# A change to a kernel

A Trainium2 kernel in raw Bass. Each change is traced through the code before it is run; then its result is given, and at the end why.

## The inputs

From the reference program:

~~~python
kernel_name = 'mk_sandwich_d1_jaxref_r8_6006b4'
~~~

The reference program's inputs, by name, type and shape:

~~~text
L0_attn_x: float32 [8, 256, 128]
L0_attn_qkv_w: float32 [384, 128]
L0_attn_out_w: float32 [128, 128]
L0_attn_hex_w: float32 [6, 128]
L0_attn_hamming_lambda_logit: float32 []
L0_attn_q6_w: float32 [6, 128]
L0_attn_transforms: float32 [7, 6, 6]
L0_attn_transform_weights: float32 [16, 7]
L0_attn_scale_logit: float32 []
L0_attn_sips_alpha: float32 [1]
L0_attn_sips_beta: float32 [1]
L0_ffn_Wqkv: float32 [6, 128, 3072]
L0_ffn_q_scale: float32 [6, 64]
L0_ffn_k_scale: float32 [6, 64]
L0_ffn_Wo: float32 [6, 1024, 128]
L0_ffn_ln_g: float32 [6, 128]
L0_ffn_ln_b: float32 [6, 128]
L0_ffn_W1: float32 [6, 128, 682]
L0_ffn_b1: float32 [6, 682]
L0_ffn_W2: float32 [6, 341, 128]
L0_ffn_b2: float32 [6, 128]
~~~

## The kernel

This version passes the check below. Parts that the changes do not touch are left out, as marked.

~~~python
from contextlib import ExitStack
import numpy as np
import concourse.bass as bass
from concourse import mybir
F32 = mybir.dt.float32
F32R = mybir.dt.float32r
BF16 = mybir.dt.bfloat16
I32 = mybir.dt.int32
ALU = mybir.AluOpType
ACT = mybir.ActivationFunctionType
AX = mybir.AxisListType
P = 128
B, T, D = 8, 256, 128
NT = B * T // P
TT = T // P
# ... lines 16 to 24 left out
DEPTH, H, HD, WIN = 6, 16, 64, 32
# ... lines 26 to 33 left out
UW = 512
UH = UW // HD
UNITS = tuple((i, j) for half in range(2) for j in (half, 2 + half) for i in range(TT))
NUN = len(UNITS)
RING = 4
NV = 2 * TT
NO = 4
GN = 4
NG = H // GN
# ... lines 43 to 46 left out
NEWTON = 3
RSQRT_STEPS = 2 + 3 * NEWTON
UP = 1
NORM_FLOOR = 1e-24
class Steps:
    def __init__(self, eng, s):
        self.eng, self.s, self.before, self.here = eng, s, 0, 0
    def body(self, before):
        self.before, self.here = before, 0
    def then_wait(self, ins, apart=None):
        self.here += 1
        ins.then_inc(self.s, 1)
        if apart is None:
            self.eng.wait_ge(self.s, self.before + self.here)
        else:
            wait_apart(self.eng, apart, self.s, self.before + self.here)
def wait_apart(eng, up, s, count):
    count = count if isinstance(count, int) else eng.to_reg(count)
    eng.wait_ge(up, 1)
    eng.wait_ge(s, count)
def rsqrt(nc, step, v, t, y, ready=None):
    step.then_wait(nc.vector.tensor_scalar(y.bitcast(I32), v.bitcast(I32), 1, None, ALU.logical_shift_right))
    step.then_wait(nc.vector.tensor_scalar(y.bitcast(I32), y.bitcast(I32), -1.0, float(RSQRT_MAGIC), ALU.mult, ALU.add))
    for k in range(NEWTON):
        step.then_wait(nc.vector.tensor_tensor(t, v, y, ALU.mult))
        step.then_wait(nc.vector.scalar_tensor_tensor(t, t, -0.5, y, ALU.mult, ALU.mult))
        last = nc.vector.scalar_tensor_tensor(y, t, 1.5, y, ALU.add, ALU.mult)
        if k < NEWTON - 1 or ready is None:
            step.then_wait(last)
        else:
            last.then_inc(ready, 1)
def token_norm(nc, dve, step, src, dst, stat, squared, squares_wanted, squares_ready, k):
    s, m, v, t, y = (stat[:, i, :] for i in range(5))
    step.then_wait(nc.vector.tensor_reduce(s, src, AX.X, ALU.add))
    step.then_wait(nc.vector.tensor_scalar(m, s, 1.0 / D, None, ALU.mult))
    nc.vector.tensor_tensor(dst, src, m.unsqueeze(2).to_broadcast([P, NT, D]), ALU.subtract).then_inc(squares_wanted, 1)
    dve.wait_ge(squares_ready, k)
    step.then_wait(nc.vector.tensor_reduce(s, squared, AX.X, ALU.add))
    step.then_wait(nc.vector.tensor_scalar(v, s, 1.0 / D, EPS, ALU.mult, ALU.add))
    rsqrt(nc, step, v, t, y)
    return y.unsqueeze(2).to_broadcast([P, NT, D])
def build_global(nc, x1, X, idf, idb, stage, x, g_qk, g_v, g_bits, g_out, g_tr, g_trw, g_scal, bit_eye, g_low, g_mask,
                 ident, w_qkv, w_loaded, scratch, inverses):
    ctx = ExitStack()
    with ctx:
        def sb(name, shape, dt=F32):
            return ctx.enter_context(nc.sbuf_tensor("g_" + name, shape, dt))
        def sem(name):
            return ctx.enter_context(nc.semaphore("g_" + name))
# ... lines 96 to 112 left out
        val = sb("val", [P, 2, 2 * TT, GH, 32])
# ... lines 114 to 116 left out
        nmx = sb("nmx", [P, NQ, 4, TT])
# ... lines 118 to 120 left out
        on = sb("on", [P, T])
# ... lines 122 to 135 left out
        x_loaded, id_loaded, w_in = sem("x_loaded"), sem("id_loaded"), sem("weights_loaded")
        dev_ready, squared, normed, step_s = sem("dev_ready"), sem("squared"), sem("normed"), sem("vector_step")
        xt_ready, xt_copied, cleared, w_split = sem("xT_ready"), sem("xT_copied"), sem("cleared"), sem("weights_split")
        half_tanh, tw_shifted, tw_exp, tw_ready = sem("half_tanh"), sem("tw_shifted"), sem("tw_exp"), sem("tw_ready")
        twT_ready, twT_copied, mixed, mix_ready, scal_ready = sem("twT_ready"), sem("twT_copied"), sem("mixed"), sem("mix_ready"), sem("scal_ready")
        mix_full, mix_high, pool_step = sem("mix_full"), sem("mix_high"), sem("pool_step")
        xs_ready, aux_ready, aux_high, aux_free = sem("xs_ready"), sem("aux_ready"), sem("aux_high"), sem("aux_free")
        bits_tanh, bits_high, bits_ready = sem("bits_tanh"), sem("bits_high"), sem("bits_ready")
        raw_ready, raw_tanh, scaled, add_ready, scored, exped = (
            sem("raw_ready"), sem("raw_tanh"), sem("scaled"), sem("addend_ready"), sem("scored"), sem("exped"))
        pT_ready, pT_copied, o_ready, o_copied = sem("pT_ready"), sem("pT_copied"), sem("o_ready"), sem("o_copied")
        o_stored, o_back, on_ready = sem("o_stored"), sem("o_back"), sem("on_ready")
        sums_back, sums_inverse, r_stored = sem("sums_back"), sem("sums_inverse"), sem("inverses_stored")
# ... lines 149 to 163 left out
        for p in range(NP):
            rest = projections(p + 1) if p + 1 < NP else []
            for Q in range(8 * p, 8 * p + 8):
                for at in "CAB":
                    if at == "C" and Q % 4 == 2 and Q >= OUT_LAG:
# ... lines 169 to 175 left out
            assert not rest
        for b in range((NQ - OUT_LAG + 3) // 4, B):
            place[4 * b + OUT_LAG, "C"] = len(order)
# ... lines 179 to 214 left out
        def _(pool):
            step = Steps(pool, pool_step)
            nc.gpsimd.memset(X[:, :, 0:1], 0.0)
            nc.gpsimd.memset(yf[0:KB, 0:2 * GC * P], 0.0).then_inc(cleared, 1)
            step.then_wait(nc.gpsimd.memset(val[:], 0.0))
            nc.gpsimd.memset(val[:, :, :, :, GD:GD + 1], 1.0).then_inc(cleared, 1)
# ... lines 221 to 224 left out
            step.then_wait(nc.gpsimd.tensor_copy(wqk_h[:], wqk_in))
            nc.gpsimd.tensor_tensor(wbits_l[:], wbits_in, wbits_h[:].bitcast(F32), ALU.subtract)
            nc.gpsimd.tensor_tensor(wqk_l[:], wqk_in, wqk_h[:].bitcast(F32), ALU.subtract).then_inc(w_split, 1)
            def split_x(p):
# ... lines 229 to 232 left out
                step.then_wait(nc.gpsimd.tensor_copy(xh[:, p % 2, :], src))
# ... lines 234 to 256 left out
        def _(act):
# ... lines 258 to 302 left out
            for Q in range(NQ + 2):
# ... lines 304 to 307 left out
                aux_step((Q, "C"))
                if Q < NQ:
                    tanh(Q, 1)
                aux_step((Q, "A"))
# ... lines 312 to 322 left out
        def _(dve):
# ... lines 324 to 328 left out
            step.then_wait(nc.vector.tensor_reduce(tw[:, 25:26], tw[:, 0:NTR], AX.X, ALU.max))
# ... lines 330 to 336 left out
            step.then_wait(nc.vector.reciprocal(tw[:, 26:27], tw[:, 24:25]))
# ... lines 338 to 342 left out
            dve.wait_ge(cleared, 1)
# ... lines 344 to 348 left out
            step.then_wait(last)
# ... lines 350 to 360 left out
            def project(k):
# ... lines 362 to 371 left out
                elif kind == "val":
                    dve.wait_ge(aux_ready, k + 1)
                    dve.wait_ge(cleared, 2)
                    if p >= 2:
                        dve.wait_ge(o_ready, 8 * (p - 1))
                    nc.vector.tensor_copy(val[:, p % 2, :, :, 0:GD], aux_bank(k).rearrange("p (t h d) -> p t h d", t=2 * TT, h=GH)).then_inc(aux_free, 1)
                elif kind == "out":
                    dve.wait_ge(aux_ready, k + 1)
                    nc.vector.tensor_copy(y[:, TT * p:TT * p + TT, :], aux[:, 0:T].rearrange("p (t d) -> p t d", t=TT)).then_inc(aux_free, 1)
# ... lines 381 to 387 left out
            def factor(Q, t):
# ... lines 389 to 393 left out
                nc.vector.scalar_tensor_tensor(diagonal, diagonal, scal[:, 7:8], mask[:].unsqueeze(1).to_broadcast([P, 4, P]),
                                               ALU.mult, ALU.add).then_inc(scaled, 1)
            def score(Q, t):
                dve.wait_ge(scaled, 2 * Q + t + 1)
# ... lines 398 to 409 left out
            for Q in range(NQ + OUT_LAG - 3):
# ... lines 411 to 413 left out
                aux_step((Q, "C"))
# ... lines 415 to 418 left out
                aux_step((Q, "A"))
# ... lines 420 to 432 left out
            step.then_wait(nc.vector.tensor_tensor(xin, xin, r, ALU.mult))
            step.then_wait(nc.vector.tensor_tensor(x1[:], x1[:], xin, ALU.add))
# ... lines 435 to 437 left out
        def _(pe):
# ... lines 439 to 450 left out
            def project(k):
# ... lines 452 to 462 left out
                elif kind == "val":
                    for t in range(2 * TT):
                        last = mm(bank[:, D * t:D * t + D], xnT[:, 4 * p + t, :], wv[:], start=True, stop=True)
                else:
                    pe.wait_ge(on_ready, p + 1)
                    for t in range(TT):
# ... lines 469 to 500 left out
            def weigh_values(Q):
# ... lines 502 to 504 left out
                s, t0 = Q // 8 % 2, TT * (Q // 4 % 2)
# ... lines 506 to 522 left out
            pe.wait_ge(w_split, 1)
            pe.wait_ge(xt_copied, 1)
            for k in range(FIRST):
                if k >= 3:
                    pe.wait_ge(aux_free, k - 2)
                if order[k][0] == "left":
                    pe.wait_ge(mix_ready, 1)
                project(k)
            pe.wait_ge(xt_copied, NT // 4)
            raw(0, 0)
            for Q in range(NQ + OUT_LAG - 3):
                if 2 <= Q < NQ + 2:
                    weigh_values(Q - 2)
                if Q < NQ:
                    addend(Q, 0)
                aux_step((Q, "C"))
                if Q < NQ:
                    raw(Q, 1)
                if 1 <= Q <= NQ:
                    transpose_probs(Q - 1, 0)
                aux_step((Q, "A"))
                if 1 <= Q <= NQ:
                    transpose_probs(Q - 1, 1)
                if Q < NQ:
                    addend(Q, 1)
                    if Q + 1 < NQ:
                        raw(Q + 1, 0)
                aux_step((Q, "B"))
            pe.wait_ge(normed, 2)
            to_features()
def build_layers(nc, x1, X, idf, idb, stage, w_loaded, w_qkv, qk_scale, w_o, ffn_par, w_1, w_2, rot, w_mask, out):
    ctx = ExitStack()
    with ctx:
        def sb(name, shape, dt=F32):
            return ctx.enter_context(nc.sbuf_tensor(name, shape, dt))
        def sem(name):
            return ctx.enter_context(nc.semaphore(name))
        wh = sb("wh", [P, 3 * INNER], F32R)
        wl = sb("wl", [P, 3 * INNER], F32R)
        wo = sb("wo", [P, QC, D])
        w1 = sb("w1", [P, 2 * FC, P])
        w2 = sb("w2", [P, FC, D])
        fpar = sb("fpar", [P, 3 + 2 * FC])
        qks = sb("qks", [P, DEPTH, 2, HD])
        rotb = sb("rotb", [P, 2, TT, 2, HD])
        rots = sb("rots", [P, 2, TT, 2, HD])
        xh = sb("xh", [P, WIN + T], F32R)
        xl = sb("xl", [P, WIN + T], F32R)
        sq = sb("sq", [P, RING, UW])
        cs = sb("cs", [P, RING, 2, UW])
        part = sb("part", [P, NUN, UW])
        nrm = sb("nrm", [P, 3, NUN * UH + TT])
        qT = sb("qT", [P, QC, T])
        kT = sb("kT", [P, QC, WIN + T])
        V = sb("V", [P, NU, H, VW])
        wmask = sb("wmask", [P, NB32 * KW], BF16)
        mx = sb("mx", [P, 2, NB32])
        pr = sb("pr", [P, 2, NB32 * KW])
        pT = sb("pT", [P, 2, NU, P])
        rden = sb("rden", [P, TT, GN])
        O = sb("O", [P, TT, H, HD])
        OT = sb("OT", [P, QC, T])
        xf = sb("xf", [P, T])
        dev = sb("dev", [P, T])
        dsq = sb("dsq", [P, T])
        dg = sb("dg", [P, TT, P])
# ... lines 589 to 594 stand in the diff
        stat = sb("stat", [P, 5, NT])
        rawb = ctx.enter_context(nc.psum_tensor("rawb", [P, 2, 512], F32))
        wide = ctx.enter_context(nc.psum_tensor("wide", [P, 2, 512], F32))
        scb = ctx.enter_context(nc.psum_tensor("scb", [P, 2, 512], F32))
        tb = ctx.enter_context(nc.psum_tensor("tb", [P, 2, 512], F32))
        const_in, wo_in, ffn_in = sem("constants_loaded"), sem("wo_loaded"), sem("ffn_weights_loaded")
        cleared, wmask_ready = sem("cleared"), sem("wmask_ready")
        v_step, p_step = sem("vector_step"), sem("pool_step")
# ... lines 603 to 609 stand in the diff
            sem("scores_ready"), sem("centered"), sem("exped"), sem("pT_ready"), sem("pT_copied"), sem("o_ready"), sem("o_read"))
        ot_ready, ot_copied, y_ready, xf_ready = sem("oT_ready"), sem("oT_copied"), sem("y_ready"), sem("xf_ready")
        mean_ready, dev_ready, dsq_ready, var_ready, dg_ready, rs_ready, xn_ready = (
            sem("mean_ready"), sem("dev_ready"), sem("dsq_ready"), sem("var_ready"), sem("diagonal_ready"), sem("rstd_ready"), sem("xn_ready"))
        h_ready, gelu_ready, hid_ready, y2_ready, x_updated = (
            sem("hidden_ready"), sem("gelu_ready"), sem("gated"), sem("ffn_ready"), sem("x_updated"))
        xt_ready, fdev_ready, fsquared, finished, stored = (
# ... lines 617 to 623 stand in the diff
        mask_in = partf[:, NUN * UW - NB32 * KW:NUN * UW]
        fdev = partf[:, 0:NT * D].rearrange("p (n d) -> p n d", d=D)
        fy = partf[:, NT * D:2 * NT * D].rearrange("p (n d) -> p n d", d=D)
        fsq = stage[:, 0:NT * D].rearrange("p (n d) -> p n d", d=D)
        def need(eng, s, count):
            if not isinstance(count, int) or count > 0:
                eng.wait_ge(s, count)
        def need_apart(eng, s, count):
            if not isinstance(count, int) or count > 0:
                wait_apart(eng, cleared, s, count)
        def layers_begun(n):
            return (n + B - 1) // B
        def layer_of(n):
            return n // B
        def walk_layers(eng, step):
            step(0, 0, True, False, False, False, first=0)
            step(1, 1, True, True, False, False)
            step(2, 2, True, True, True, False)
            with eng.Fori(3, B - 1) as b:
                step(b, b, True, True, True, True)
            step(B - 1, B - 1, True, True, True, True, following=1)
            with eng.Fori(1, DEPTH - 1) as l:
                step(l * B, 0, True, True, True, True, first=l)
                with eng.Fori(1, B - 1) as b:
                    step(l * B + b, b, True, True, True, True)
                step(l * B + B - 1, B - 1, True, True, True, True, following=l + 1)
            step(LAST - B, 0, True, True, True, True, first=DEPTH - 1)
            with eng.Fori(1, B) as b:
                step(LAST - B + b, b, True, True, True, True)
            step(LAST, 0, False, True, True, True)
            step(LAST + 1, 1, False, False, True, True)
            step(LAST + 2, 2, False, False, False, True)
        def walk(eng, top, step):
            top(0)
            step(0, 0, True, False, False, False)
            step(1, 1, True, True, False, False)
            step(2, 2, True, True, True, False)
            with eng.Fori(3, B) as b:
                step(b, b, True, True, True, True)
            with eng.Fori(1, DEPTH) as l:
                top(l)
                with eng.Fori(0, B) as b:
                    step(l * B + b, b, True, True, True, True)
            step(LAST, 0, False, True, True, True)
            step(LAST + 1, 1, False, False, True, True)
            step(LAST + 2, 2, False, False, False, True)
        block = ctx.enter_context(nc.Block())
        @block.sync
        def _(sp):
            sp.sem_inc(x_updated, B)
            sp.sem_inc(hid_ready, UP)
            for dst, src in ((rotb[:], rot), (qks[:], qk_scale), (mask_in, w_mask)):
                sp.dma_start(dst, src).then_inc(const_in, 16)
            def load_ffn(l):
                for dst, src in ((w1[:], w_1), (w2[:], w_2), (fpar[:], ffn_par)):
                    sp.dma_start(dst, src[l]).then_inc(ffn_in, 16)
            def layer(l, more):
                move_values(l * B)
                if more:
                    sp.wait_ge(w_low, sp.to_reg(WPARTS * (l + 1)))
                    sp.dma_start(stage[:], w_qkv[l + 1]).then_inc(w_loaded, 16)
                sp.wait_ge(y_ready, sp.to_reg(B * l))
                sp.dma_start(wo[:], w_o[l]).then_inc(wo_in, 16)
                move_values(l * B + 1)
                sp.wait_ge(x_updated, sp.to_reg(B + l * B))
                load_ffn(l)
                with sp.Fori(2, B) as b:
                    move_values(l * B + b)
            def move_values(n):
                sp.wait_ge(v_copied, sp.to_reg((n + 1) * NV))
                for dst, src in ((V[WIN:P, 0, :, :], V[0:P - WIN, 1, :, :]), (V[0:WIN, 2, :, :], V[P - WIN:P, 1, :, :]),
                                 (V[WIN:P, 2, :, :], V[0:P - WIN, 3, :, :])):
                    sp.dma_start(dst, src).then_inc(v_moved, 16)
            sp.dma_start(wo[:], w_o[0]).then_inc(wo_in, 16)
            load_ffn(0)
            sp.wait_ge(cleared, 1)
            move_values(0)
            sp.wait_ge(w_low, WPARTS)
            sp.dma_start(stage[:], w_qkv[1]).then_inc(w_loaded, 16)
            with sp.Fori(1, B) as b:
                move_values(b)
            with sp.Fori(1, DEPTH - 1) as l:
                layer(l, True)
            layer(DEPTH - 1, False)
        @block.gpsimd
        def _(pool):
# ... lines 710 to 715 stand in the diff
            nc.gpsimd.memset(kT[:, :, 0:WIN], 0.0)
            nc.gpsimd.memset(xh[:, 0:WIN].bitcast(F32), 0.0)
            nc.gpsimd.memset(xl[:, 0:WIN].bitcast(F32), 0.0).then_inc(cleared, 1)
            pool.wait_ge(cleared, 1)
            pool.wait_ge(const_in, 16 * CONSTS)
            nc.gpsimd.tensor_copy(wmask[:], mask_in).then_inc(wmask_ready, 1)
            pool.wait_ge(wmask_ready, 1)
            BODY = 1
            def prepare(n, b):
                step_p.body(n * BODY)
                wait_apart(pool, cleared, x_updated, n + 1)
                need_apart(pool, v_ready, n * NV)
                need_apart(pool, added, n * NUN)
                nc.gpsimd.tensor_copy(xh[0:64, WIN:WIN + T], X[0:64, b, 1:1 + T])
                step_p.then_wait(nc.gpsimd.tensor_copy(xh[64:P, WIN:WIN + T], X[64:P, b, 0:T]), cleared)
                nc.gpsimd.tensor_tensor(xl[0:64, WIN:WIN + T], X[0:64, b, 1:1 + T], xh[0:64, WIN:WIN + T].bitcast(F32), ALU.subtract)
                nc.gpsimd.tensor_tensor(xl[64:P, WIN:WIN + T], X[64:P, b, 0:T], xh[64:P, WIN:WIN + T].bitcast(F32),
                                        ALU.subtract).then_inc(xs_ready, 1)
                assert step_p.here == BODY
            def split_low(l, k):
                at = slice(UW * PARTS[k], UW * PARTS[k] + UW)
                pool.wait_ge(w_high, l * WPARTS + k + 1)
                nc.gpsimd.tensor_tensor(wl[:, at], stage[:, at], wh[:, at].bitcast(F32), ALU.subtract).then_inc(w_low, 1)
            def add_turned(n, u):
                pool.wait_ge(turned, n * NUN + u + 1)
                if u == 0:
                    pool.wait_ge(xs_ready, n + 1)
                need(pool, tq_ready, (n - 1) * NUN + u + 1)
                dst = part[:, u, :].rearrange("p (h s e) -> p h s e", s=2, e=HD // 2)
                c, s = (cs[:, u % RING, k, :].rearrange("p (h s e) -> p h s e", s=2, e=HD // 2) for k in range(2))
                nc.gpsimd.tensor_tensor(dst[:, :, 0, :], c[:, :, 0, :], s[:, :, 1, :], ALU.add)
                nc.gpsimd.tensor_tensor(dst[:, :, 1, :], c[:, :, 1, :], s[:, :, 0, :], ALU.add).then_inc(added, 1)
            def apply_norms(a, u, F):
                pool.wait_ge(root_ready, a + 1)
                pool.wait_ge(added, a * NUN + u + 1)
                if u == 0 and F:
                    pool.wait_ge(xs_ready, a + 2)
# ... lines 753 to 758 stand in the diff
                later = first is not None and not (isinstance(first, int) and first == 0)
                if F:
                    prepare(n, b)
                if isinstance(first, int) and first == 0:
                    pool.wait_ge(xs_ready, 1)
                    for k in range(WPARTS):
                        split_low(0, k)
                if A:
                    apply_norms(n-1, 0, F)
                    apply_norms(n-1, 1, F)
                    apply_norms(n-1, 2, F)
                    apply_norms(n-1, 3, F)
                    apply_norms(n-1, 4, F)
                if F:
                    add_turned(n, 0)
                if A:
                    apply_norms(n-1, 5, F)
                if F:
                    add_turned(n, 1)
                    add_turned(n, 2)
                if A:
                    apply_norms(n-1, 6, F)
                    apply_norms(n-1, 7, F)
                if F:
                    add_turned(n, 3)
                    add_turned(n, 4)
                if later:
                    for k in range(3, WPARTS):
                        split_low(first, k)
                if following is not None:
                    for k in range(3):
                        split_low(following, k)
                if F:
# ... lines 792 to 797 stand in the diff
            def top(l):
                pass
            def square(n, u):
                act.wait_ge(raw_ready, n * NUN + u + 1)
                if u % 2 == 0:
                    need(act, norm_done, n * (NUN // 2) + u // 2 - 1)
                nc.scalar.activation(sq[:, u % RING, :], rawb[:, u % 2, :], ACT.Square).then_inc(squared, 1)
            def copy_qk(a, u):
                i, j = UNITS[u]
                act.wait_ge(tq_ready, a * NUN + u + 1)
                if u == 0:
                    need(act, s_ready, a * NG)
                c0 = 4 * (j % 2)
                dst = qT[:, c0:c0 + 4, P * i:P * i + P] if j < 2 else kT[:, c0:c0 + 4, WIN + P * i:WIN + P * i + P]
                nc.scalar.activation(dst, wide[:, u % 2, :].rearrange("p (c t) -> p c t", c=4), ACT.Copy).then_inc(tq_copied, 1)
            def copy_values(n, j):
                if j == 0:
                    need(act, o_ready, n * NG)
                act.wait_ge(v_ready, n * NV + j + 1)
                half, i = j // TT, j % TT
                nc.scalar.activation(V[:, 2 * i + 1, 8 * half:8 * half + 8, 0:HD], scb[:, j % 2, :].rearrange("p (h d) -> p h d", d=HD),
                                     ACT.Copy).then_inc(v_copied, 1)
            def probs(a, g):
                act.wait_ge(centered, a * NG + g + 1)
                nc.scalar.activation(pr[:, g % 2, :], pr[:, g % 2, :], ACT.Exp, scale=QK_SCALE).then_inc(exped, 1)
            def copy_pT(a, g):
                act.wait_ge(pt_ready, a * NG + g + 1)
                need(act, o_ready, a * NG + g - 1)
                nc.scalar.activation(pT[:, g % 2, :, :], scb[:, g % 2, :].rearrange("p (u q) -> p u q", u=NU), ACT.Copy).then_inc(pt_copied, 1)
            def copy_oT(t, k):
                if k == 0:
                    need(act, y_ready, t)
                act.wait_ge(ot_ready, t * NO + k + 1)
                i, c = k % 2, 4 * (k // 2)
                nc.scalar.activation(OT[:, c:c + 4, P * i:P * i + P], wide[:, k % 2, :].rearrange("p (c q) -> p c q", c=4),
                                     ACT.Copy).then_inc(ot_copied, 1)
            def diagonals(r, n):
                act.wait_ge(root_ready, n)
                for i in range(TT):
                    last = nc.scalar.activation(dg[:, i, :], idf[:], ACT.Copy, scale=nrm[:, 2, NORMS + i:NORMS + i + 1])
                last.then_inc(dg_ready, 1)
            def split_high(l, k):
                if k == 0:
                    act.wait_ge(w_loaded, 16 * (l + 1))
                if not isinstance(l, int) or l > 0:
                    if k < 4:
                        act.wait_ge(raw_ready, l * B * NUN - NUN + 2 * k + 2)
                    else:
                        act.wait_ge(v_ready, l * B * NV - NV + 2 * (k - 4) + 2)
                at = slice(UW * PARTS[k], UW * PARTS[k] + UW)
                nc.scalar.activation(wh[:, at], stage[:, at], ACT.Copy).then_inc(w_high, 1)
            def align(t, bt):
                act.wait_ge(residual, t + 1)
                need(act, dev_ready, t)
                nc.scalar.activation(xf[0:64, :], X[0:64, bt, 1:1 + T], ACT.Copy)
                nc.scalar.activation(xf[64:P, :], X[64:P, bt, 0:T], ACT.Copy).then_inc(xf_ready, 1)
            def square_dev(t):
                act.wait_ge(dev_ready, t + 1)
                need(act, var_ready, t)
                nc.scalar.activation(dsq[:], dev[:], ACT.Square).then_inc(dsq_ready, 1)
            def gelu(r, j):
                if j == 0:
                    act.wait_ge(ffn_in, 16 * FFN_PARTS * layers_begun(r + 1))
                act.wait_ge(h_ready, r * FC + j + 1)
                act.wait_ge(hid_ready, UP + r * FC + max(j - 1, 0))
                nc.scalar.activation(gl[:, j % 2, :], tb[:, j % 2, 0:T], ACT.Gelu, bias=fpar[:, 3 + FC + j:4 + FC + j]).then_inc(gelu_ready, 1)
            def step(n, b, F, A, C, E, first=None, following=None):
# ... lines 865 to 868 left out
                later = first is not None and not (isinstance(first, int) and first == 0)
                bt = (b + B - 2) % B
                if C:
# ... lines 872 to 877 left out
                if A:
# ... lines 879 to 883 left out
                if A:
# ... lines 885 to 889 left out
                if A:
# ... lines 891 to 893 left out
                if A:
# ... lines 895 to 897 left out
                if A:
# ... lines 899 to 901 left out
                if C:
# ... lines 903 to 905 left out
                if A:
                    probs(a, 0)
                    copy_qk(a, 5)
                if F:
                    square(n, 3)
                if A:
                    copy_qk(a, 6)
                if F:
                    square(n, 4)
                if A:
                    copy_qk(a, 7)
                    probs(a, 1)
                    copy_pT(a, 0)
                if F:
                    square(n, 5)
                if A:
                    copy_pT(a, 1)
                if later:
                    split_high(first, 4)
                    split_high(first, 5)
                if following is not None:
                    for k in range(3):
                        split_high(following, k)
                if A:
                    probs(a, 2)
                if C:
                    square_dev(t)
                if A:
                    copy_pT(a, 2)
                    probs(a, 3)
                if F:
                    square(n, 6)
                if A:
                    copy_pT(a, 3)
                if F:
                    square(n, 7)
                    copy_values(n, 0)
                    copy_values(n, 1)
            walk_layers(act, step)
            act.wait_ge(fdev_ready, 1)
            nc.scalar.activation(fsq, fdev, ACT.Square).then_inc(fsquared, 1)
            act.wait_ge(finished, 1)
            act.dma_start(out.rearrange("(n p) d -> p n d", p=P), x1[:]).then_inc(stored, 16)
            act.wait_ge(stored, 16)
        @block.vector
        def _(dve):
            step_v = Steps(dve, v_step)
            A_BODY = 2 * NG
            E_BODY = 1
            a_step = sem("vector_attention_step")
            e_step = sem("vector_ffn_step")
            step_a, step_e = Steps(dve, a_step), Steps(dve, e_step)
            def scale_rotation(l, k):
                if k == 0:
                    dve.wait_ge(const_in, 16 * CONSTS)
                nc.vector.tensor_tensor(
                    rots[:, k, :, :, :].rearrange("p i c d -> p (i c) d"), rotb[:, k, :, :, :].rearrange("p i c d -> p (i c) d"),
                    qks[:, bass.ds(l, 1), k, :].to_broadcast([P, 2 * TT, HD]), ALU.mult).then_inc(rot_ready, 1)
                if k == 0:
                    dve.wait_ge(wmask_ready, 1)
                wait_apart(dve, cleared, rot_ready, 2 * l + k + 1)
            def rotate(n, u):
                i, j = UNITS[u]
                dve.wait_ge(squared, n * NUN + u + 1)
                need(dve, added, n * NUN + u + 1 - RING)
                dst = cs[:, u % RING, :, :].rearrange("p k (h d) -> p k h d", d=HD)
                src = rawb[:, u % 2, :].rearrange("p (h d) -> p h d", d=HD).unsqueeze(1).to_broadcast([P, 2, UH, HD])
# ... lines 973 to 994 stand in the diff
                s3 = scb[:, g % 2, :].rearrange("p (u k) -> p u k", u=NB32)
                step_a.then_wait(nc.vector.tensor_reduce(mx[:, g % 2, :], s3, AX.X, ALU.max))
                nc.vector.tensor_tensor(pr[:, g % 2, :].rearrange("p (u k) -> p u k", u=NB32), s3,
                                        mx[:, g % 2, :].unsqueeze(2).to_broadcast([P, NB32, KW]), ALU.subtract).then_inc(centered, 1)
            def take_o(a, g):
                dve.wait_ge(o_ready, a * NG + g + 1)
                if g == 0:
                    need(dve, ot_ready, a * NO)
                ov = wide[:, :, 0:GN * VW].rearrange("p i (h v) -> p i h v", h=GN)
                step_a.then_wait(nc.vector.reciprocal(rden[:].unsqueeze(3), ov[:, :, :, HD:VW]))
                nc.vector.tensor_tensor(O[:, :, GN * g:GN * g + GN, :], ov[:, :, :, 0:HD],
                                        rden[:].unsqueeze(3).to_broadcast([P, TT, GN, HD]), ALU.mult).then_inc(o_read, 1)
            def add_attention(t, bt):
                dve.wait_ge(y_ready, t + 1)
                nc.vector.tensor_tensor(X[:, bt, 1:1 + T], X[:, bt, 1:1 + T], tb[:, 1, 0:T], ALU.add).then_inc(residual, 1)
            def deviate(t):
                dve.wait_ge(xf_ready, t + 1)
                dve.wait_ge(mean_ready, t + 1)
                nc.vector.tensor_tensor(dev[:], xf[:], tb[:, 1, 0:T], ALU.subtract).then_inc(dev_ready, 1)
            def norm_x(r):
                dve.wait_ge(ffn_in, 16 * FFN_PARTS * layers_begun(r + 1))
                dve.wait_ge(rs_ready, r + 1)
                step_e.then_wait(nc.vector.tensor_tensor(t1[:], dev[:], tb[:, 0, 0:T], ALU.mult))
                nc.vector.tensor_scalar(xn[:], t1[:], fpar[:, 0:1], fpar[:, 1:2], ALU.mult, ALU.add).then_inc(xn_ready, 1)
            def gate(r, j):
                dve.wait_ge(gelu_ready, r * FC + j + 1)
                nc.vector.scalar_tensor_tensor(hid[:, j, :], tb[:, j % 2, T:2 * T], fpar[:, 3 + j:4 + j], gl[:, j % 2, :],
                                               ALU.add, ALU.mult).then_inc(hid_ready, 1)
            def add_ffn(r, br):
                dve.wait_ge(y2_ready, r + 1)
                nc.vector.scalar_tensor_tensor(X[:, br, 1:1 + T], tb[:, 0, 0:T], fpar[:, 2:3], X[:, br, 1:1 + T],
                                               ALU.add, ALU.add).then_inc(x_updated, 1)
            def step(n, b, F, A, C, E, first=None):
                a, t, r = n - 1, n - 2, n - 3
                bt, br = (b + B - 2) % B, (b + B - 3) % B
                step_v.body(n * V_BODY)
                step_a.body(a * A_BODY)
                step_e.body(r * E_BODY)
                if first is not None:
                    scale_rotation(first, 0)
                    scale_rotation(first, 1)
                if F:
                    rotate(n, 0)
                if C:
                    add_attention(t, bt)
                if E:
                    norm_x(r)
                if F:
                    sum_squares(n, 0)
                if F:
                    rotate(n, 1)
                if E:
                    gate(r, 0)
                if F:
                    rotate(n, 2)
                if E:
                    gate(r, 1)
                if A:
                    center(a, 0)
                if E:
                    gate(r, 2)
                if A:
                    center(a, 1)
                if F:
                    rotate(n, 3)
                    rotate(n, 4)
                    sum_squares(n, 2)
                if E:
                    add_ffn(r, br)
                if C:
                    deviate(t)
                if A:
                    take_o(a, 0)
                    center(a, 2)
                    take_o(a, 1)
                    center(a, 3)
                if F:
                    rotate(n, 5)
                if A:
                    take_o(a, 2)
                if F:
                    rotate(n, 6)
                    rotate(n, 7)
                if A:
                    take_o(a, 3)
                if F:
                    sum_squares(n, 4)
# ... lines 1082 to 1088 stand in the diff
            step(1, 1, True, True, False, False)
            step(2, 2, True, True, True, False)
            with dve.Fori(3, B) as b:
                step(b, b, True, True, True, True)
            with dve.Fori(1, DEPTH) as l:
                step(l * B, 0, True, True, True, True, first=l)
                with dve.Fori(1, B) as b:
                    step(l * B + b, b, True, True, True, True)
            step(LAST, 0, False, True, True, True)
            step(LAST + 1, 1, False, False, True, True)
            step(LAST + 2, 2, False, False, False, True)
            step_v.body((LAST + 2) * V_BODY)
            for i in range(NT // 4):
                dve.wait_ge(xt_ready, i + 1)
                step_v.then_wait(nc.vector.tensor_copy(fy[:, 4 * i:4 * i + 4, :], (rawb, wide)[i // 2][:, i % 2, :].rearrange("p (n d) -> p n d", n=4)))
            f = token_norm(nc, dve, step_v, fy, fdev, stat, fsq, fdev_ready, fsquared, 1)
            step_v.then_wait(nc.vector.tensor_tensor(fdev, fdev, f, ALU.mult))
            nc.vector.tensor_tensor(x1[:], x1[:], fdev, ALU.add).then_inc(finished, 1)
        @block.tensor
        def _(pe):
            mm = nc.tensor.matmul
            def top(l):
                pass
            def raw(n, l, u):
                i, j = UNITS[u]
                if u == 0:
                    pe.wait_ge(xs_ready, n + 1)
                if u % 2 == 0:
                    pe.wait_ge(w_low, WPARTS * l + 1 + u // 2)
                need(pe, squared, n * NUN + u - 1)
                need(pe, turned, n * NUN + u - 1)
                ps, cols = rawb[:, u % 2, :], slice(UW * j, UW * j + UW)
                x_hi, x_lo = xh[:, WIN + P * i:WIN + P * i + P], xl[:, WIN + P * i:WIN + P * i + P]
                mm(ps, x_hi, wh[:, cols], start=True, stop=False)
                mm(ps, x_hi, wl[:, cols], start=False, stop=False)
                mm(ps, x_lo, wh[:, cols], start=False, stop=True).then_inc(raw_ready, 1)
            def values(n, l, j):
                half, i = j // TT, j % TT
                if j == 0:
                    pe.wait_ge(w_low, WPARTS * l + 5)
                if j == 2:
                    pe.wait_ge(w_low, WPARTS * layer_of(n) + 6)
                if j >= 2:
                    pe.wait_ge(v_copied, n * NV + j - 1)
                x_hi, x_lo = xh[:, WIN + P * i:WIN + P * i + P], xl[:, WIN + P * i:WIN + P * i + P]
                ps, cols = scb[:, j % 2, :], slice(2 * INNER + UW * half, 2 * INNER + UW * half + UW)
                mm(ps, x_hi, wh[:, cols], start=True, stop=False)
                mm(ps, x_hi, wl[:, cols], start=False, stop=False)
                mm(ps, x_lo, wh[:, cols], start=False, stop=True).then_inc(v_ready, 1)
            def transpose_qk(a, u, C):
                pe.wait_ge(scaled, a * NUN + u + 1)
                if u < 2:
                    if C:
                        pe.wait_ge(ot_copied, (a - 1) * NO + 3 + u)
                else:
                    pe.wait_ge(tq_copied, a * NUN + u - 1)
                for c in range(4):
                    last = nc.tensor.transpose(wide[:, u % 2, P * c:P * c + P], part[:, u, P * c:P * c + P], idf[:])
                last.then_inc(tq_ready, 1)
            def scores(a, g):
                if g in (0, 2):
                    pe.wait_ge(tq_copied, a * NUN + (NUN // 2 if g == 0 else NUN))
                if g < 2:
                    pe.wait_ge(v_copied, a * NV + 3 + g)
                else:
                    pe.wait_ge(pt_copied, a * NG + g - 1)
# ... lines 1155 to 1166 left out
            def weigh_values(a, g):
                wait_apart(pe, cleared, pt_copied, a * NG + g + 1)
                if g == 0:
                    pe.wait_ge(tq_copied, (a + 1) * NUN)
                    wait_apart(pe, cleared, v_moved, 16 * VMOVES * (a + 1))
# ... lines 1172 to 1189 left out
            def project_out(t, half):
                if half == 0:
                    pe.wait_ge(wo_in, 16 * layers_begun(t + 1))
                    need(pe, dev_ready, t)
# ... lines 1194 to 1203 left out
            def variances(t, E):
# ... lines 1205 to 1207 left out
                for i in range(TT):
                    last = mm(tb[:, 0, i:i + 1], dsq[:, P * i:P * i + P], mean1[:, 0:1], start=True, stop=True)
                last.then_inc(var_ready, 1)
            def spread_root(r):
                pe.wait_ge(dg_ready, r + 1)
                for i in range(TT):
                    last = mm(tb[:, 0, P * i:P * i + P], ones[:], dg[:, i, :], start=True, stop=True)
                last.then_inc(rs_ready, 1)
            def hidden(r, j, C):
# ... lines 1217 to 1219 left out
                if j == 1:
                    if C:
# ... lines 1222 to 1231 left out
            def step(n, b, F, A, C, E):
                a, t, r = n - 1, n - 2, n - 3
                l = n // B
                if A:
                    values(a, l, 2)
                if C:
                    transpose_o(t, 0)
                    transpose_o(t, 1)
                if A:
                    values(a, l, 3)
                if C:
# ... lines 1243 to 1248 left out
                if C:
                    project_out(t, 1)
                if A:
                    transpose_qk(a, 0, C)
                if E:
                    spread_root(r)
                if A:
                    transpose_qk(a, 1, C)
                if F:
                    raw(n, l, 2)
                if E:
                    hidden(r, 0, C)
                if A:
                    transpose_qk(a, 2, C)
                    transpose_qk(a, 3, C)
                if E:
                    hidden(r, 1, C)
                if A:
                    transpose_qk(a, 4, C)
                if E:
                    hidden(r, 2, C)
                if A:
                    scores(a, 0)
                    transpose_qk(a, 5, C)
# ... lines 1273 to 1275 left out
                if A:
                    transpose_qk(a, 6, C)
                    transpose_probs(a, 0)
                    transpose_qk(a, 7, C)
                if F:
                    raw(n, l, 4)
                if C:
# ... lines 1283 to 1287 left out
                if A:
# ... lines 1289 to 1296 left out
                if A:
# ... lines 1298 to 1301 left out
                if A:
# ... lines 1303 to 1305 left out
                if C:
# ... lines 1307 to 1311 left out
            pe.wait_ge(x_updated, B + LAST)
            for i in range(NT // 4):
                for q in range(4):
                    k = 4 * i + q
                    last = nc.tensor.transpose((rawb, wide)[i // 2][:, i % 2, P * q:P * q + P],
                                               X[:, k // TT, 1 + P * (k % TT):1 + P * (k % TT) + P], idf[:])
# ... lines 1318 to 1320 left out
        def sb(name, shape, dt=F32):
            return ctx.enter_context(nc.sbuf_tensor(name, shape, dt))
# ... lines 1323 to 1334 left out
def constants():
# ... lines 1336 to 1341 left out
    seen = (j >= a) & (j <= a + WIN) & ((u > 0) | (j >= WIN))
# ... lines 1343 to 1357 left out
    def by_token(first, second):
        return np.concatenate([first, second], 0).T.reshape(TT, P, HD)
# ... lines 1360 to 1375 left out
    for at in range(0, KB, 2 * NB):
# ... lines 1377 to 1414 left out
~~~

## The check

Each version is built for the chip and then run in the instruction-level simulator with its race detector on. The run must end, and the outputs must be finite and agree with the reference within bounds. A version can fail by a data race, a semaphore race, a deadlock, NaN or inf, wrong values, a read of memory that it has not written, or a refusal by the build. The simulator fills memory that was never written with NaN and refuses most reads of bytes that still belong to an earlier tile. The race detector takes semaphore waits and drains, with what follows from them, as order. Queue order serves between TensorE's matmuls and transposes, except in the row-tile case below; on another engine it does not order a compute instruction's write after an earlier compute instruction's read, whatever the distance. It also counts as data races, when nothing orders them, two engines on one PSUM bank and 32-partition quadrant, reads included; two matmuls from different row tiles of one tiling mode into one bank and quadrant; and two Pool instructions in which different Q7 cores both read or both write the same 16 partitions, the cores being counted from each operand's start partition. A wait on an engine's compute instruction covers its earlier compute instructions. Most reads of SBUF or PSUM bytes last written under another tensor's name are refused, padding included.

## Change 1, to the kernel above

~~~diff
--- before.py
+++ after.py
@@ -589,6 +589,7 @@
         t1 = sb("t1", [P, T])
         xn = sb("xn", [P, T])
         mean1 = sb("mean1", [P, P])
+        minus_half = sb("minus_half", [P, NUN * UH + TT])
         ones = sb("ones", [P, P])
         gl = sb("gl", [P, 2, T])
         hid = sb("hid", [P, FC, T])
@@ -603,7 +604,7 @@
         w_high, w_low, rot_ready = sem("w_high"), sem("w_low"), sem("rot_ready")
         xs_ready, raw_ready, squared, turned, added, norm_done = (
             sem("xs_ready"), sem("raw_ready"), sem("squared"), sem("turned"), sem("added"), sem("norm_done"))
-        root_ready, scaled, tq_ready, tq_copied = sem("root_ready"), sem("qk_scaled"), sem("qkT_ready"), sem("qkT_copied")
+        sums_ready, root_ready, scaled, tq_ready, tq_copied = sem("sums_ready"), sem("root_ready"), sem("qk_scaled"), sem("qkT_ready"), sem("qkT_copied")
         residual = sem("residual_added")
         v_ready, v_copied, v_moved = sem("v_ready"), sem("v_copied"), sem("v_moved")
         s_ready, centered, exped, pt_ready, pt_copied, o_ready, o_read = (
@@ -617,7 +618,7 @@
             sem("xT_ready"), sem("final_dev_ready"), sem("final_squared"), sem("finished"), sem("stored"))
         LAST = DEPTH * B
         NORMS = NUN * UH
-        V_BODY = 1 + RSQRT_STEPS - 1
+        V_BODY = 0
         CONSTS, FFN_PARTS, WPARTS, VMOVES = 3, 3, 6, 3
         PARTS = (0, 2, 1, 3, 4, 5)
         partf = part[:].rearrange("p a t -> p (a t)")
@@ -710,6 +711,7 @@
             step_p = Steps(pool, p_step)
             nc.gpsimd.memset(mean1[:], 1.0 / D)
             nc.gpsimd.memset(ones[:], 1.0)
+            nc.gpsimd.memset(minus_half[:], -0.5)
             nc.gpsimd.memset(V[0:WIN, 0, :, :], 0.0)
             nc.gpsimd.memset(V[:, 1, :, HD:VW], 1.0)
             nc.gpsimd.memset(V[:, 3, :, HD:VW], 1.0)
@@ -753,6 +755,12 @@
                 p3 = part[:, u, :].rearrange("p (h d) -> p h d", d=HD)
                 nc.gpsimd.tensor_tensor(p3, p3, nrm[:, 2, UH * u:UH * u + UH].unsqueeze(2).to_broadcast([P, UH, HD]),
                                         ALU.mult).then_inc(scaled, 1)
+            def roots(n, F, C):
+                lo, hi = 0 if F else NORMS, NORMS + TT if C else NORMS
+                pool.wait_ge(sums_ready, n + 1)
+                need_apart(pool, scaled, n * NUN if F else LAST * NUN)
+                nc.gpsimd.tensor_tensor(nrm[:, 2, lo:hi], nrm[:, 0, lo:hi], minus_half[:, lo:hi], ALU.pow).then_inc(root_ready, 1)
+                wait_apart(pool, cleared, root_ready, n + 1)
             def top(l):
                 pass
             def step(n, b, F, A, C, E, first=None, following=None):
@@ -792,6 +800,8 @@
                     add_turned(n, 5)
                     add_turned(n, 6)
                     add_turned(n, 7)
+                if F or C:
+                    roots(n, F, C)
             walk_layers(pool, step)
         @block.scalar
         def _(act):
@@ -973,22 +983,20 @@
                 tab = rots[:, j // 2, i, :, :].unsqueeze(2).to_broadcast([P, 2, UH, HD])
                 nc.vector.tensor_tensor(dst, src, tab, ALU.mult).then_inc(turned, 1)
             def sum_squares(n, u):
+                if u == 0:
+                    need(dve, root_ready, n)
                 dve.wait_ge(squared, n * NUN + u + 2)
                 nc.vector.tensor_reduce(nrm[:, 0, UH * u:UH * u + 2 * UH],
                                         sq[:, u % RING:u % RING + 2, :].rearrange("p k (h d) -> p (k h) d", d=HD), AX.X, ALU.add).then_inc(norm_done, 1)
             def roots(n, t, F, C):
                 lo, hi = 0 if F else NORMS, NORMS + TT if C else NORMS
-                v, s, y = (nrm[:, i, lo:hi] for i in range(3))
                 if F:
                     dve.wait_ge(norm_done, (n + 1) * (NUN // 2))
-                    need(dve, scaled, n * NUN)
                     last = nc.vector.tensor_scalar(nrm[:, 0, 0:NORMS], nrm[:, 0, 0:NORMS], NORM_FLOOR, None, ALU.max)
                 if C:
                     dve.wait_ge(var_ready, t + 1)
                     last = nc.vector.tensor_scalar(nrm[:, 0, NORMS:NORMS + TT], tb[:, 0, 0:TT], EPS, None, ALU.add)
-                step_v.then_wait(last)
-                rsqrt(nc, step_v, v, s, y, root_ready)
-                wait_apart(dve, cleared, root_ready, n + 1)
+                last.then_inc(sums_ready, 1)
             def center(a, g):
                 dve.wait_ge(s_ready, a * NG + g + 1)
                 need(dve, pt_ready, a * NG + g - 1)
@@ -1082,7 +1090,7 @@
                     sum_squares(n, 6)
                 if F or C:
                     roots(n, t, F, C)
-                assert step_a.here == (A_BODY if A else 0) and step_v.here == (V_BODY if F or C else 0)
+                assert step_a.here == (A_BODY if A else 0) and step_v.here == 0
                 assert step_e.here == (E_BODY if E else 0)
             dve.wait_ge(cleared, 1)
             step(0, 0, True, False, False, False, first=0)
~~~

### Trace

1. The hunks, in order.
   - A new SBUF tensor `minus_half`, [128, 66] fp32 (`NORMS` = 8·8 = 64, `TT` = 2).
   - A new semaphore `sums_ready`.
   - `V_BODY` becomes 0.
   - Pool sets `minus_half` to -0.5.
   - Pool gains `roots`, which raises `nrm` row 0 to the power -0.5 into row 2 and increments `root_ready`.
   - The Pool step calls it when F or C holds.
   - DVE `sum_squares` waits on `root_ready` at u = 0. DVE `roots` loses its Newton steps and its waits on `scaled` and `root_ready`, and now increments `sums_ready`.
   - The assertion on `step_v.here` becomes 0.

2. Allocation and operands. `minus_half` adds 264 bytes per partition; the growth is small and the total cannot be formed. One more semaphore stands against the 256 on the core, of which some are reserved, and no printed list comes near that. The `pow` instruction takes three fp32 SBUF operands of equal shape from partition 0, so the Trainium skill's rule that GpSimd cannot touch PSUM is kept. The variances in `tb` are still read by DVE. Whether Pool's two-tensor form offers `pow` the Trainium skill does not say; it remains a small build risk. The code builds a full exponent tensor, which fits a two-tensor instruction.

3. Initialisation of the new reads. `minus_half` is written before the memset that ends `.then_inc(cleared, 1)`, and Pool runs `pool.wait_ge(cleared, 1)` before any step. That wait covers the earlier memsets, also across Q7 cores. Row 0 at n = 0 and 1 (C false) is read in 0:64 only, after four `sum_squares` have written it. At n = 2, hi = 66, and DVE has just written columns 64:66 from `tb`. No unwritten read.

4. Counts. DVE runs `roots` for n = 0 to LAST+1, where LAST = 48: F for 0..47, C for 2..49. That is 50 increments of `sums_ready`, one per call, because only `last` carries it. Pool's `walk_layers` visits the same n: 0, 1, 2, the loop 3..6, 7, the layers, then 48, 49, 50; at 50 neither F nor C holds. Pool waits for n + 1: 1 at n = 0, 21 at n = 20, 50 at n = 49. When C and F both hold, the increment is on the second DVE instruction; a wait on it covers the first.

5. Pool's own overwrite of row 2. `apply_norms(n-1, u)` reads row 2 and increments `scaled`. Do all eight finish before the `pow`? At n = 20 they are issued earlier in the step, and `need_apart(pool, scaled, n * NUN)` waits for 160, which is 20·8. At n = 48 and 49 the count is 384, reached by `apply_norms(47, 7)` in step 48. At n = 0 the integer 0 is skipped, with nothing to protect. Closed. The reverse direction closes by `pool.wait_ge(root_ready, a + 1)`.

6. ACT also reads row 2, columns 64:66, in `diagonals(r, n)` after `root_ready` reaches n. Could Pool's `roots(n)` overwrite them during that read? Pool has no wait on `dg_ready`. The chain is: `last.then_inc(dg_ready, 1)`; `pe.wait_ge(dg_ready, r + 1)` in `spread_root`; `rs_ready`; then DVE `dve.wait_ge(rs_ready, r + 1)` in `norm_x(r)`, which stands in DVE step n before `roots(n)`. `sums_ready` follows, and Pool waits for it. For n = 3..49 E is true, so the chain exists each time; n = 2 has no earlier reader.

7. DVE overwriting row 0 while Pool reads it. In F steps `need(dve, root_ready, n)` precedes the first `sum_squares`, and Pool's `roots(n-1)` is the n-th increment. The later sums u = 2, 4, 6 are behind the same wait. At n = 48 and 49 no `sum_squares` runs. There DVE writes columns 64:66 only, after `norm_x(n-3)`, whose `rs_ready` depends on `diagonals` having seen `root_ready` at n. So Pool's previous read is complete in both tails.

8. The PSUM read of the variances. Is `tb[:, 0, 0:TT]` still protected against `spread_root` in the next step? It waits `dg_ready`, which follows ACT's wait on `root_ready`. Pool increments that only after `sums_ready`, attached to the DVE instruction that reads `tb`. The protection is kept through one more engine. The writers of bank 0 in the left-out lines cannot be checked.

9. Removed DVE waits. The old self-waits also drained DVE at the end of a step, so same-engine overwrites need another look.
   - `rots` is rewritten by `scale_rotation` at step l·8 after `rotate(l·8-1, 7)` read it. Between them `take_o(a, 3)` has `step_a.then_wait` on its reciprocal, which covers the earlier rotations.
   - `cs` rewrites keep `need(dve, added, ...)`, which shows that Pool consumed the slot.
   - `rden` and `mx` meet `step_a` waits of the next centers or of `take_o`. `rden` after `take_o(a, 2)` rests on `o_ready` as before, with no removed wait between the two calls.
   - `t1` in steps 49 and 50, where A is false: `xn` reads `t1` at 49, and the gates of step 49 wait on `gelu_ready`, which needs hidden products of `xn`. The PE wait on `xn_ready` stands in lines left out, but no removed line belonged to it.
   - The in-place maximum on row 0 keeps the wait on `norm_done` for all four sums, and the next write waits on `root_ready`.

10. Deadlock. DVE step n stops in `sum_squares(n, 0)` until Pool ends step n-1. Pool there needs `turned` for n-1, and `tq_ready` for n-2 from PE step n-1. For n = 20 these need rotations, centers and `take_o` of DVE step 19, all issued before. `prepare(n)` now comes after `roots(n-1)`. Could PE need it sooner? It waits `v_ready` at n·4, and `values(n-1, 3)` is at the start of PE step n, so nothing of step n-1 could have used it. `variances` belongs to PE step n-1 and needs `dev_ready` from DVE step n-1. The weight splits with `following` and `later` stand before `roots`, so they are not held back. No cycle appears.

11. Final phase. `step_v.body((LAST + 2) * V_BODY)` gives 0, and no increment of `v_step` occurs in the loop, so the first final copy waits for 1. `token_norm` keeps `rsqrt` with its own `stat`. The counts agree.

12. Values. The maximum keeps q and k sums at 1e-24 or more, so the power is at most 1e12, finite. The variances have EPS added. The true power replaces three Newton steps, and nothing else in the scale changes. Row 1 of `nrm` has no reader left in the printed lines.

13. Weighing. The riskiest new access is Pool's write of row 2 beside ACT's `diagonals`, closed by `dve.wait_ge(rs_ready, r + 1)` ahead of `sums_ready`. The remaining doubt is the legality of `pow` on Pool and a few left-out lines. The forecast is a pass.

Verdict before the run: it passes the check (chance of passing: 86 in 100).

### Result

The version passed the check. It also gave the right result on a Trainium2 chip.

## Why change 1 passed

A near version failed with a data race:

~~~text
RaceCondition: Serialization hazard (Pool instruction with Q7 core 4 reading SBUF partitions 64-79 then Pool instruction with Q7 core 0 reading SBUF partitions 64-79): the earlier instruction is Pool instruction #72 and engine Pool is only synchronized with Pool instructions through #71 when the current instruction issues; two Q7 cores both reading, or both writing, the same 16 SBUF partitions at the same time can corrupt data and hang the Pool engine (seen on trn2 hardware). Make the Pool engine wait for the earlier instruction's completion before it issues the current one.
Earlier instruction:
[cut]
~~~

From that version to this one:

~~~diff
--- before.py
+++ after.py
@@ -759,7 +759,7 @@
                 lo, hi = 0 if F else NORMS, NORMS + TT if C else NORMS
                 pool.wait_ge(sums_ready, n + 1)
-                if n is not None:
-                    need_apart(pool, scaled, n * NUN if F else LAST * NUN)
+                need_apart(pool, scaled, n * NUN if F else LAST * NUN)
                 nc.gpsimd.tensor_tensor(nrm[:, 2, lo:hi], nrm[:, 0, lo:hi], minus_half[:, lo:hi], ALU.pow).then_inc(root_ready, 1)
+                wait_apart(pool, cleared, root_ready, n + 1)
             def top(l):
                 pass
~~~

The place where this most easily breaks is on Pool itself. `roots` reads all 128 partitions from start 0, so core 4 reads 64-79. The next Pool compute work is `prepare(n + 1)`, whose copy reads `X[64:P, b, 0:T]` from start partition 64, so core 0 reads 64-79. The waits in `prepare` name `x_updated`, `v_ready` and `added`. The last `added` increment is issued before the `pow`, so none is a later Pool completion that covers it.

What closes it is `wait_apart(pool, cleared, root_ready, n + 1)`, which waits on the `pow` itself before the next Pool instruction.

The near version lacks exactly that line. Its `if n is not None:` is inert, since `n` is never None. Its message names core 4, then core 0, on 64-79, with Pool "only synchronized with Pool instructions through #71" when #72 is the earlier one. The pair is likely the `pow` and that copy: `added` orders everything up to the last `add_turned`, not the `pow`.

The rule, two Q7 cores reading the same 16 partitions unordered, comes from the check and the message.

The trace in hindsight. The forecast was right, but the deciding risk was not examined. The counts recompute: 66 columns make 264 bytes, `sums_ready` gets 50 increments, `scaled` reaches 160 and 384. Step 6 closes the ACT read of row 2, and step 5 the Pool overwrite. Neither looks at the Pool instruction after the `pow`, and step 1 omits the closing `wait_apart`; step 13 names a different riskiest access. The pass settles step 2's doubt that Pool takes `pow`: it built, and the chip result was right. Step 8's other bank writers and step 9's wait on `xn_ready` rested on left-out lines; step 6 rested on a `diagonals` call that is not printed.

To carry over. When work moves to Pool, compare the new instruction's start partition with those of the Pool instructions before and after it; where the starts differ and both read or both write the same 16 partitions, find a wait on the completion of the earlier one or of a later Pool compute instruction, or an explicit drain between them.
